# A change to a kernel

A Trainium2 kernel in raw Bass. Each change is traced through the code before it is run; then its result is given, and at the end why.

## The inputs

From the reference program:

~~~python
kernel_name = 'mk_flamingo_gated_d2_seqx_r8_6d8ba3'
~~~

The reference program's inputs, by name, type and shape:

~~~text
x: float32 [16, 128, 128]
ctx_1024: float32 [16, 77, 128]
g_xattn: float32 [2]
g_ffn: float32 [2]
L0_xattn_Wq: float32 [128, 128]
L0_xattn_bq: float32 [128]
L0_xattn_Wk: float32 [128, 128]
L0_xattn_bk: float32 [128]
L0_xattn_Wv: float32 [128, 128]
L0_xattn_bv: float32 [128]
L0_xattn_Wo: float32 [128, 128]
L0_xattn_bo: float32 [128]
L0_ffn_norm1_w: float32 [128]
L0_ffn_norm2_w: float32 [128]
L0_ffn_wq: float32 [128, 128]
L0_ffn_wk: float32 [128, 128]
L0_ffn_wv: float32 [128, 128]
L0_ffn_wo: float32 [128, 128]
L0_ffn_router_w: float32 [128, 8]
L0_ffn_sh_gate: float32 [128, 256]
L0_ffn_sh_up: float32 [128, 256]
L0_ffn_sh_down: float32 [256, 128]
L0_ffn_e_gate: float32 [8, 128, 256]
L0_ffn_e_up: float32 [8, 128, 256]
L0_ffn_e_down: float32 [8, 256, 128]
L1_xattn_w_sim: float32 [384]
L1_xattn_b_sim: float32 [1]
L1_xattn_W_qv: float32 [512, 128]
L1_xattn_b_qv: float32 [128]
L1_ffn_Wg: float32 [16, 128]
L1_ffn_We_gate: float32 [16, 64, 128]
L1_ffn_We_up: float32 [16, 64, 128]
L1_ffn_We_down: float32 [16, 128, 64]
L1_ffn_Ws_gate: float32 [256, 128]
L1_ffn_Ws_up: float32 [256, 128]
L1_ffn_Ws_down: float32 [128, 256]
L1_ffn_Wsg: float32 [1, 128]
~~~

## The kernel

This version passes the check below. Parts that the changes do not touch are left out, as marked.

~~~python
from contextlib import ExitStack
import concourse.bass as bass
from concourse import mybir
F32 = mybir.dt.float32
BF16 = mybir.dt.bfloat16
F32R = mybir.dt.float32r
I32 = mybir.dt.int32
U32 = mybir.dt.uint32
ALU = mybir.AluOpType
ACT = mybir.ActivationFunctionType
AX = mybir.AxisListType
P = 128
B = 16
D = 128
H = 16
DH = D // H
TC = 77
L = TC // H
NK = L * H
G = 4
GB = B // G
GT = GB * P
SCALE = float(DH) ** -0.5
LN_EPS = 1e-5
# ... lines 25 to 33 stand in the diff
PIECE = 32
LAG = 3
def build(nc, a, out):
    NC0 = E0 * F0 // P
    NC1 = E1 * F1 // P
    TURNS = [(0, 4), (4, 8), (8, 10)]
# ... lines 40 to 44 left out
    with ExitStack() as ctx:
# ... lines 46 to 49 left out
        PS = ctx.enter_context(nc.psum_tensor("PS", [P, 8, 512], F32))
        X = sb("X", [P, B, D])
        Z = sb("Z", [P, B, D])
        ctx_nat = sb("ctx_nat", [TC, B, D])
        ctx_t = sb("ctx_t", [P, B, TC])
        stats = sb("stats", [P, B, 6])
        mean, var, rstd, nmr, r2 = (sb(n, [P, B]) for n in ("mean", "var", "rstd", "nmr", "r2"))
        t_a, t_b, t_c = (sb(n, [P, B]) for n in ("t_a", "t_b", "t_c"))
        identf = sb("identf", [P, P])
        identb = sb("identb", [P, P], BF16)
        hmask = sb("hmask", [P, H])
# ... lines 61 to 64 left out
        bo_r = sb("bo_r", [P, D])
        bqv_r = sb("bqv_r", [P, D])
        tgb = sb("tgb", [P, D])
        bsim_c = sb("bsim_c", [P, 1])
        wqv = sb("wqv", [P, 4, D])
        wr0 = sb("wr0", [P, E0])
        wr1_nat = sb("wr1_nat", [E1 + 1, D])
# ... lines 72 to 75 left out
        XG = sb("XG", [P, GB, D])
        XGT = sb("XGT", [P, GT])
        HG1 = sb("HG1", [P, GB, D])
        work = [sb(f"work{k}", [P, GT]) for k in range(6)]
# ... lines 80 to 101 left out
        with ExitStack() as early:
            def sbe(name, shape, dt=F32):
                return early.enter_context(nc.sbuf_tensor(name, shape, dt))
            w_nat = sbe("w_nat", [P, 4, D])
            w_t = sbe("w_t", [P, 4, D])
            QA = work[0]
            KA4 = sbe("KA4", [P, GB, NK])
            VA4 = sbe("VA4", [P, GB, NK])
            V2 = work[1][:, 0:2 * D].rearrange("p (b d) -> p b d", b=2)
            mxA = sbe("mxA", [P, GB, H])
            PA = sbe("PA", [P, GB, L, H])
            PAT = work[2][:, 0:2 * P]
            wqkv = sbe("wqkv", [P, 3 * D])
            wo = sbe("wo", [P, D])
            XNB = [sbe(f"XNB{u}", [P, D]) for u in range(2)]
            XNT = [sbe(f"XNT{u}", [P, D]) for u in range(2)]
            T32 = sbe("T32", [P, 2, D])
            QS = [sbe(f"QS{u}", [P, H, SLOT], BF16) for u in range(2)]
            KS = [sbe(f"KS{u}", [P, H, SLOT], BF16) for u in range(2)]
            KT = [[sbe(f"KT{u}{v}", [P, H // 2, P], BF16) for v in range(2)] for u in range(2)]
# ... lines 122 to 132 stand in the diff
        W1H = [sb(f"W1H_{k}", [P, NC1 + 2, P], F32R) for k in KINDS]
        W1L = [sb(f"W1L_{k}", [P, NC1 + 2, P], F32R) for k in KINDS]
        WH, WL = [W0H, W1H], [W0L, W1L]
        BC, SG, HH = work[0:2], work[2:4], work[4:6]
        HHI = [sb(f"HHI{u}", [P, GT], F32R) for u in range(LAG)]
        HLO = [sb(f"HLO{u}", [P, GT], F32R) for u in range(LAG)]
# ... lines 139 to 148 left out
        def stage(name, **by):
            made = {}
            for eng, names in by.items():
                for n in names.split():
                    made[n] = sem(f"{name}_{n}")
                    at_one[eng].append(made[n])
            return made
        x_in, ctx_in, small_in, wa_in, wb_in, wr_in, wqv_in = (
            sem(n) for n in ("x_in", "ctx_in", "small_in", "wa_in", "wb_in", "wr_in", "wqv_in"))
        raw_in = [sem(f"raw_in{k}") for k in range(6)]
        halved = sem("halved")
        turn_ps, turn_hi, turn_lo = sem("turn_ps"), sem("turn_hi"), sem("turn_lo")
        consts, pool_c, dve_c = sem("consts"), sem("pool_c"), sem("dve_c")
        tg_ready, pre_ps, pre_sb = sem("tg_ready"), sem("pre_ps"), sem("pre_sb")
# ... lines 163 to 169 stand in the diff
        r_chain = [sem(f"r{m}_chain") for m in range(2)]
        m_sem = stage("m", pe="bc g u down yn", act="bc_sb silu hi yt", dve="hid lo yx x st", pool="scaled")
        c_sem = stage("c", pe="t s bt at bbt hq hc o", act="xt exp bexp at_sb hq_sb",
                      dve="xn e3 mx a bb bc hcr xh wb xu x", pool="cg xb")
        c_chain = sem("c_chain")
        ln_chain, m_ln = sem("ln_chain"), sem("m_ln")
# ... lines 176 to 181 left out
        def mixtures(eng, chunks, first_steps, matching):
# ... lines 183 to 187 left out
            with eng.Fori(0, G - 2) as i:
# ... lines 189 to 196 left out
        def is_last(g):
            return isinstance(g, int) and g == G - 1
# ... lines 199 to 203 left out
        def row(ap, n):
            return ap.rearrange("(a n) -> a n", a=1).broadcast_to([n, ap.shape[0]])
        def col(ap):
            return ap.rearrange("(n a) -> n a", a=1)
        @block.sync
        def _(sp):
            sp.dma_start(X[:], a["x"].rearrange("b s d -> s b d")).then_inc(x_in, 16)
            sp.dma_start(ctx_nat[:], a["ctx_1024"].rearrange("b s d -> s b d")).then_inc(ctx_in, 16)
            for i, n in enumerate(("Wq", "Wk", "Wv", "Wo")):
# ... lines 213 to 219 stand in the diff
                if k == 2:
                    sp.wait_ge(halved, 1)
                if n == "down":
                    sp.dma_start(r[:, 0:NC0, :], a["L0_ffn_e_down"].rearrange("e (c f) d -> f (e c) d", c=F0 // P)).then_inc(raw_in[k], 16)
                    sp.dma_start(r[:, NC0:NC0 + 2, :], a["L0_ffn_sh_down"].rearrange("(c f) d -> f c d", f=P)).then_inc(raw_in[k], 16)
                else:
                    sp.dma_start(r[:, 0:NC0, :].rearrange("d (e f) c -> d e (f c)", e=E0),
                                 a["L0_ffn_e_" + n].rearrange("e d f -> d e f")).then_inc(raw_in[k], 16)
                    sp.dma_start(r[:, NC0:NC0 + 2, :].rearrange("d a c -> d (a c)"), a["L0_ffn_sh_" + n]).then_inc(raw_in[k], 16)
            sp.dma_start(wr1_nat[0:E1, :], a["L1_ffn_Wg"]).then_inc(wr_in, 16)
            sp.dma_start(wr1_nat[E1:E1 + 1, :], a["L1_ffn_Wsg"]).then_inc(wr_in, 16)
            sp.dma_start(wqv[:], a["L1_xattn_W_qv"].rearrange("(k d) n -> d k n", d=D)).then_inc(wqv_in, 16)
            for k, n in enumerate(KINDS):
                r = raw[(k + 1) % 2]
                if k < 2:
                    sp.wait_ge(halved, k + 2)
                else:
                    sp.wait_ge(turn_ps, 3)
                if n == "down":
                    sp.dma_start(r[:, 0:NC1, :].rearrange("d c (a f) -> d (c a) f", a=2),
                                 a["L1_ffn_We_down"].rearrange("e d f -> d e f")).then_inc(raw_in[3 + k], 16)
                    sp.dma_start(r[:, NC1:NC1 + 2, :].rearrange("d a f -> d (a f)"), a["L1_ffn_Ws_down"]).then_inc(raw_in[3 + k], 16)
                else:
                    sp.dma_start(r[:, 0:NC1, :], a[f"L1_ffn_We_{n}"].rearrange("(c a) f d -> (a f) c d", a=2)).then_inc(raw_in[3 + k], 16)
                    sp.dma_start(r[:, NC1:NC1 + 2, :], a[f"L1_ffn_Ws_{n}"].rearrange("(c f) d -> f c d", f=P)).then_inc(raw_in[3 + k], 16)
            for g in range(G):
                sp.wait_ge(m_sem["x"], G + g + 2)
                sp.dma_start(out[g * GB:(g + 1) * GB].rearrange("b s d -> s b d"), X[:, g * GB:(g + 1) * GB, :]).then_inc(out_done, 16)
            sp.wait_ge(out_done, 16 * G)
        @block.gpsimd
        def _(pool):
            for s in at_one["pool"]:
                pool.sem_inc(s, 1)
            n = [0]
            def step(ins):
                n[0] += 1
                ins.then_inc(pool_c, 1)
                pool.wait_ge(pool_c, n[0])
            step(pool.memset(identf[:], 0.0))
            step(pool.affine_select(out=identf[:], in_=identf[:], compare_op=ALU.not_equal, fill=1.0, base=0,
                                    pattern=[[-1, P]], channel_multiplier=1))
            step(pool.tensor_copy(identb[:], identf[:]))
            step(pool.memset(hmask[:], 1.0))
            step(pool.affine_select(out=hmask[:], in_=hmask[:], compare_op=ALU.is_ge, fill=0.0, base=0,
# ... lines 264 to 270 stand in the diff
                step(pool.memset(KS[u][:].bitcast(F32), 0.0))
                pool.memset(KS[u][:, :, 48:50], 1.0)
                pool.memset(KT[u][0][:].bitcast(F32), 0.0)
                pool.memset(KT[u][1][:].bitcast(F32), 0.0)
            step(pool.memset(CS[:].bitcast(F32), 0.0))
# ... lines 276 to 279 left out
            step(pool.memset(sel1[:].bitcast(F32), 0.0))
            step(pool.tensor_copy(iota_e[:], iota_i[:]))
            for p in range(3):
                step(pool.affine_select(out=sel0[:], in_=sel0[:], compare_op=ALU.not_equal, fill=1.0,
                                        base=-PIECE * p, pattern=[[-1, E0], [0, P]], channel_multiplier=1))
                step(pool.affine_select(out=sel1[:, 0:NC1, :].rearrange("p c (a f) -> p c a f", a=2),
# ... lines 286 to 288 left out
                step(pool.affine_select(out=sel1[:, NC1, :], in_=sel1[:, NC1, :],
# ... lines 290 to 292 left out
            for k in range(3):
                pool.wait_ge(raw_in[k], 32)
                step(pool.tensor_copy(W0H[k][:], raw[k % 2][:]))
                pool.tensor_tensor(W0L[k][:], raw[k % 2][:], W0H[k][:].bitcast(F32), ALU.subtract).then_inc(halved, 1)
            with pool.Fori(0, B // 2) as i:
# ... lines 298 to 301 left out
            def low_tokens(m, g):
                pool.wait_ge(r_sem[m]["ht"], g * 2 + 3)
                at = bass.ds(g * GT, GT)
                pool.tensor_tensor(H2L[:, at], HT[m][side(m, g)][:], H2H[:, at].bitcast(F32), ALU.subtract).then_inc(r_sem[m]["low"], 1)
            for g in range(G):
                low_tokens(0, g)
            def chunks(m, g, inserts):
                n, per = NCH[m], MOE[m]["per"]
                base = g * n + OFF[m][0]
                for c in range(n):
                    if c < NSC[m]:
# ... lines 313 to 315 left out
                        pool.tensor_tensor(SG[c % 2][:], SG[c % 2][:], BC[e % 2][:], ALU.mult).then_inc(m_sem["scaled"], 1)
                    for f in inserts.get(c, ()):
                        f()
            def matching(g):
                def context(j):
                    pool.wait_ge(c_sem["hq"], g + 1)
                    pool.tensor_copy(CG[:, j:j + 2, :], ctx_nat[:, bass.ds(g * GB + j, 2), :]).then_inc(c_sem["cg"], 1)
                def bias(j):
                    pool.wait_ge(c_sem["xn"], g + 2)
                    Xg = X[:, bass.ds(g * GB + j, 2), :]
                    pool.tensor_tensor(Xg, Xg, tgb[:].unsqueeze(1).broadcast_to([P, 2, D]), ALU.add).then_inc(c_sem["xb"], 1)
# ... lines 327 to 330 left out
        def _(act):
            smalls = [(gates[:, 0:2], row(a["g_xattn"], P)), (gates[:, 2:4], row(a["g_ffn"], P)),
                      (bq_c[:], col(a["L0_xattn_bq"])), (bk_c[:], col(a["L0_xattn_bk"])), (bv_c[:], col(a["L0_xattn_bv"])),
                      (bo_r[:], row(a["L0_xattn_bo"], P)), (n1w[:], col(a["L0_ffn_norm1_w"])), (n2w[:], col(a["L0_ffn_norm2_w"])),
                      (w1_c[:], col(a["L1_xattn_w_sim"][0:D])), (w2s[:], col(a["L1_xattn_w_sim"][D:2 * D])),
                      (w3s[:], col(a["L1_xattn_w_sim"][2 * D:3 * D])), (bsim_c[:], row(a["L1_xattn_b_sim"], P)),
# ... lines 337 to 339 left out
            for s in at_one["act"]:
                act.sem_inc(s, 1)
# ... lines 342 to 344 left out
            act.activation(w_t[:].rearrange("p a b -> p (a b)"), PS[:, 0, :], ACT.Copy).then_inc(pre_sb, 1)
            for k in range(4):
                act.wait_ge(pre_ps, 2 + k)
                act.activation(ctx_t[:, 4 * k:4 * k + 4, :], PS[:, 1 + k, 0:4 * TC].rearrange("p (a b) -> p a b", a=4),
                               ACT.Copy).then_inc(pre_sb, 1)
            def attention_in(g):
                act.wait_ge(a_sem["t"], g + 2)
                act.wait_ge(a_sem["kv"], g + 1)
                act.activation(XGT[:], PS[:, 0, :], ACT.Copy).then_inc(a_sem["xt"], 1)
            def attention_out(g):
                act.wait_ge(a_sem["d"], g + 2)
                act.activation(PA[:], PA[:], ACT.Exp, scale=SCALE).then_inc(a_sem["e"], 1)
                act.wait_ge(a_sem["pt"], g + 2)
                act.wait_ge(a_sem["y"], g + 1)
                act.activation(PAT, PS[:, 5, 0:2 * P], ACT.Copy).then_inc(a_sem["pt_sb"], 1)
            attention_in(0)
            with act.Fori(0, G - 1) as g:
# ... lines 362 to 364 left out
            def slot(s, u0):
                def batch(k):
                    return s + k, (u0 + k) % 2
                def ok(k):
                    return not isinstance(s, int) or 0 <= s + k < B
# ... lines 370 to 378 stand in the diff
                if ok(3):
                    b, u = batch(3)
                    act.wait_ge(b_sem["t"], b + 2)
                    act.activation(XNT[u][:], PS[:, 4, 3 * D:4 * D], ACT.Copy, scale=n1w[:]).then_inc(b_sem["xt"], 1)
                if ok(0):
                    exp(0, 3)
                if ok(1):
                    b, u = batch(1)
                    act.wait_ge(b_sem["qm_t"], b + 2)
                    act.activation(QM[u][:].rearrange("p c s -> p (c s)"), PS[:, 5, :].bitcast(BF16), ACT.Copy).then_inc(b_sem["qm_sb"], 1)
                if ok(2):
# ... lines 390 to 399 stand in the diff
                    b, u = batch(3)
                    act.wait_ge(b_sem["t32"], b + 2)
                    if not (isinstance(b, int) and b < 2):
                        act.wait_ge(b_sem["qm_t"], b)
                    act.activation(QS[u][:, :, 0:24].rearrange("p h (c d) -> p h c d", c=3),
                                   T32[:, 0, :].rearrange("p (h d) -> p h d", h=H).unsqueeze(2).broadcast_to([P, H, 3, DH]),
                                   ACT.Copy).then_inc(b_sem["h"], 1)
                    act.activation(KS[u][:, :, 16:40].rearrange("p h (c d) -> p h c d", c=3),
# ... lines 408 to 419 stand in the diff
                if m == 1:
                    act.wait_ge(R["lg"], g + 1)
                    act.wait_ge(R["low"], g + 1)
                elif g >= 2:
                    act.wait_ge(R["lg"], g)
                    act.wait_ge(R["low"], g)
                scale = {"scale": n2w[:]} if m == 0 else {}
                act.activation(HT[m][side(m, g)][:], PS[:, RB[m][side(m, g)], :], ACT.Copy, **scale).then_inc(R["ht"], 1)
                act.activation(H2H[:, bass.ds(g * GT, GT)], PS[:, RB[m][side(m, g)], :], ACT.Copy, **scale).then_inc(R["ht"], 1)
# ... lines 429 to 433 left out
            act.activation(LG[:, :, 0:E0], LG[:, :, 0:E0], ACT.Exp).then_inc(R["e1"], 1)
            act.wait_ge(R["e2"], 2)
            act.activation(wsel[:, :, 1], wsel[:, :, 1], ACT.Exp).then_inc(R["e2"], 1)
            for k in range(2):
                act.wait_ge(R["ct"], k + 2)
                act.activation(CWT[:, k * 1024:(k + 1) * 1024], PS[:, 2 + k, :].bitcast(BF16), ACT.Copy).then_inc(R["ct_sb"], 1)
            S = m_sem
            def chunks(m, g, inserts):
                n, per = NCH[m], MOE[m]["per"]
                base = g * n + OFF[m][0]
                start = isinstance(g, int) and m == 0 and g == 0
                def leading(k):
# ... lines 446 to 448 left out
                    act.activation(HHI[turn_of(m, g, k)][:], HH[k % 2][:], ACT.Copy).then_inc(S["hi"], 1)
                for c in range(n):
                    if first_of_expert(m, c):
# ... lines 452 to 454 left out
                        act.activation(BC[e % 2][:], PS[:, 4, :], ACT.Copy).then_inc(S["bc_sb"], 1)
# ... lines 456 to 464 left out
            def out_t(m, g):
# ... lines 466 to 468 left out
                act.activation(YT[:], PS[:, 6, :], ACT.Copy).then_inc(S["yt"], 1)
            def turn(t):
                def go():
                    act.wait_ge(turn_ps, t + 1)
                    if t == 9:
                        act.activation(wr1[:], PS[:, TB[t % 2], 0:E1 + 1], ACT.Copy).then_inc(turn_hi, 1)
                    else:
                        c0, c1 = TURNS[t % 3]
                        act.activation(W1H[t // 3][:, c0:c1, :], PS[:, TB[t % 2], 0:(c1 - c0) * P].rearrange("p (c f) -> p c f", f=P),
                                       ACT.Copy).then_inc(turn_hi, 1)
                return go
            def matching(g):
                def xt():
                    act.wait_ge(c_sem["t"], g + 2)
                    act.wait_ge(c_sem["o"], g + 1)
                    act.activation(XGT[:], PS[:, 7, :], ACT.Copy).then_inc(c_sem["xt"], 1)
                def exps():
                    act.wait_ge(c_sem["mx"], g + 2)
                    for j in range(GB):
                        act.activation(AM[:, j, :], PS[:, 7, j * TC:(j + 1) * TC], ACT.Exp, bias=nmx[:, j:j + 1],
                                       accum_out=suma[:, j:j + 1]).then_inc(c_sem["exp"], 1)
                def bexp():
                    act.wait_ge(c_sem["bt"], g * 2 + 3)
                    act.activation(BB[0:GB, :], PS[0:GB, 5, 0:P], ACT.Exp, bias=bm[:], accum_out=bs[:, 0:1]).then_inc(c_sem["bexp"], 1)
                def at_sb():
                    act.wait_ge(c_sem["at"], g + 2)
                    act.activation(AMT, PS[0:TC, 7, :], ACT.Copy).then_inc(c_sem["at_sb"], 1)
                def hq_sb():
                    act.wait_ge(c_sem["hq"], g + 2)
                    act.activation(HQ, PS[:, 7, :], ACT.Copy).then_inc(c_sem["hq_sb"], 1)
                def rexp():
                    act.wait_ge(r_sem[1]["e1"], g * 2 + 2)
                    act.activation(LG[:, 0:GB, :], LG[:, 0:GB, :], ACT.Exp).then_inc(r_sem[1]["e1"], 1)
                def ct_sb():
                    act.wait_ge(r_sem[1]["ct"], g + 2)
                    act.activation(CWT[:, bass.ds(g * GT, GT)], PS[:, 5, 0:GT // 2].bitcast(BF16), ACT.Copy).then_inc(r_sem[1]["ct_sb"], 1)
# ... lines 505 to 511 left out
            act.activation(HHI[(every - 1) % LAG][:], HH[1][:], ACT.Copy).then_inc(S["hi"], 1)
            out_t(1, G)
        @block.vector
        def _(dve):
# ... lines 516 to 553 left out
            for s in at_one["dve"]:
                dve.sem_inc(s, 1)
# ... lines 556 to 567 left out
            def norm(g):
# ... lines 569 to 584 left out
            def values_out(g):
                dve.wait_ge(a_sem["v2"], g + 2)
                dve.wait_ge(a_sem["y"], g + 1)
                dve.tensor_tensor(V2, PS[:, 3, 0:2 * D].rearrange("p (b d) -> p b d", b=2),
                                  bo_r[:].unsqueeze(1).broadcast_to([P, 2, D]), ALU.add).then_inc(a_sem["v2_sb"], 1)
            def less_row_maximum(g):
# ... lines 591 to 593 left out
                A(dve.tensor_reduce(mxA[:], S4.rearrange("p (b l h) -> p b h l", b=GB, h=H), AX.X, ALU.max))
                dve.wait_ge(a_sem["pt"], g + 1)
                dve.tensor_tensor(PA[:], S4.rearrange("p (b l h) -> p b l h", b=GB, h=H),
                                  mxA[:].unsqueeze(2).broadcast_to([P, GB, L, H]), ALU.subtract).then_inc(a_sem["d"], 1)
            def probabilities(g):
                dve.wait_ge(a_sem["e"], g + 2)
                A(dve.tensor_reduce(mxA[:], PA[:].rearrange("p b l h -> p b h l"), AX.X, ALU.add))
                A(dve.reciprocal(mxA[:], mxA[:]))
                dve.tensor_tensor(PA[:], PA[:], mxA[:].unsqueeze(2).broadcast_to([P, GB, L, H]), ALU.mult).then_inc(a_sem["p"], 1)
            def attended(g):
                dve.wait_ge(a_sem["y"], g + 2)
                Xg = X[:, bass.ds(g * GB, GB), :]
                for u in range(2):
                    Xu = Xg.rearrange("p (k u) d -> p k u d", u=2)[:, :, u, :]
                    ins = dve.scalar_tensor_tensor(out=Xu, in0=PS[:, 6 + u, 0:2 * D].rearrange("p (b d) -> p b d", b=2),
                                                   scalar=tg[:, 0:1], in1=Xu, op0=ALU.mult, op1=ALU.add)
# ... lines 610 to 614 left out
            norm(0)
            queries_keys_values(0)
            values_out(0)
            with dve.Fori(0, G - 1) as g:
                norm(g + 1)
# ... lines 620 to 630 left out
            lnc(dve.tensor_tensor(t_a[:], rstd[:], rstd[:], ALU.mult))
            lnc(dve.tensor_tensor(t_c[:], t_a[:], var[:], ALU.mult))
            rsqrt(r2[:], t_c[:], RMS_EPS)
            PER = 6
            Bc = Chain(b_chain, PER)
            def slot(s, u0):
                def batch(k):
                    return s + k, (u0 + k) % 2
                def ok(k):
                    return not isinstance(s, int) or 0 <= s + k < B
                def rowmax(k, j):
                    b, u = batch(k)
# ... lines 643 to 645 left out
                if ok(1):
# ... lines 647 to 649 left out
                    b, u = batch(1)
                    dve.wait_ge(b_sem["max"], b * 4 + 5)
                    dve.wait_ge(b_sem["q_t"], b + 2)
# ... lines 653 to 655 left out
                if ok(2):
                    b, u = batch(2)
                    Bc.begin(b)
                    dve.wait_ge(b_sem["h"], b * 2 + 3)
                    q, k = T32[:, 0, :].rearrange("p (h d) -> p h d", h=H), T32[:, 1, :].rearrange("p (h d) -> p h d", h=H)
                    Bc(dve.tensor_tensor(q, q, QS[u][:, :, 0:8], ALU.subtract), 1)
                    Bc(dve.tensor_tensor(k, k, KS[u][:, :, 16:24], ALU.subtract), 1)
                    Bc(dve.tensor_copy(QS[u][:, :, 32:48].rearrange("p h (c d) -> p h c d", c=2),
                                       q.unsqueeze(2).broadcast_to([P, H, 2, DH])), 1)
                    Bc(dve.tensor_copy(KS[u][:].rearrange("p h (c d) -> p h c d", c=2)[:, :, :, 8:16],
                                       k.unsqueeze(2).broadcast_to([P, H, 2, DH])), 1)
                    Bc(dve.memset(QS[u][:, :, 48:50], 0.0), 1)
                    Bc(dve.tensor_tensor(QS[u][:, :, 24:32], q, QS[u][:, :, 32:40], ALU.subtract), 1)
                    dve.tensor_tensor(KS[u][:, :, 0:8], k, KS[u][:, :, 8:16], ALU.subtract).then_inc(b_sem["split"], 1)
                    Bc.end()
                if ok(3):
                    b, u = batch(3)
                    dve.wait_ge(b_sem["qkv"], b + 2)
                    if not (isinstance(b, int) and b == 0):
# ... lines 675 to 682 stand in the diff
                    dve.wait_ge(b_sem["k_t"], b + 2)
                    src = PS[:, 6, :].bitcast(BF16)
                    dve.tensor_copy(KT[u][0][0:64].rearrange("p c s -> p (c s)"), src[0:64, :])
# ... lines 686 to 697 stand in the diff
                        dve.wait_ge(b_sem["t"], b)
                        dve.wait_ge(b_sem["z0"], b)
                    normalise(XNB[u][:], b).then_inc(b_sem["xn"], 1)
                if ok(2):
                    rowmax(2, 0)
                if ok(0):
                    b, u = batch(0)
                    dve.wait_ge(b_sem["wo"], b + 2)
                    dve.wait_ge(b_sem["z0"], b + 2)
                    dve.tensor_tensor(Z[:, b, :], PS[:, 7, 360:488], Z[:, b, :], ALU.add).then_inc(b_sem["z"], 1)
# ... lines 708 to 719 stand in the diff
            lnc(dve.tensor_tensor(t_c[:], t_c[:], var[:], ALU.add))
            rsqrt(r2[:], t_c[:], RMS_EPS)
            def less_maximum(m, C, nb):
                R, E = r_sem[m], (E0, E1)[m]
                EW = E + m
                LGb, LGm, tb = LG[:, 0:nb, 0:EW], LG[:, 0:nb, 0:E], first(t_b, nb)
                wide = tb.unsqueeze(2).broadcast_to([P, nb, E])
                C(dve.tensor_copy(LGb, PS[:, LB[m], 0:nb * EW].rearrange("p (b e) -> p b e", b=nb)))
                C(dve.tensor_reduce(tb, LGm, AX.X, ALU.max))
                if m == 1:
                    C(dve.tensor_scalar(LG[:, 0:nb, E1:E1 + 1], LG[:, 0:nb, E1:E1 + 1], -1.0, None, ALU.mult))
                dve.tensor_tensor(LGm, LGm, wide, ALU.subtract).then_inc(R["e1"], 1)
            def two_largest(m, g, C, nb):
                R, E = r_sem[m], (E0, E1)[m]
                EW = E + m
                LGm, PRm, tb = LG[:, 0:nb, 0:E], PR[:, 0:nb, 0:E], first(t_b, nb)
                wide = tb.unsqueeze(2).broadcast_to([P, nb, E])
                dve.wait_ge(R["e1"], g * 2 + 3)
                C(dve.tensor_reduce(tb, LGm, AX.X, ALU.add))
                C(dve.reciprocal(tb, tb))
                C(dve.tensor_tensor(PRm, LGm, wide, ALU.mult))
# ... lines 741 to 749 left out
            def weights_of_two(m, g, C, nb):
                R, E = r_sem[m], (E0, E1)[m]
                tb = first(t_b, nb)
                w0, w1, p0, p1 = wsel[:, 0:nb, 0], wsel[:, 0:nb, 1], top[:, 0:nb, 0], top[:, 0:nb, 1]
                if m == 0:
# ... lines 755 to 757 left out
                    C(dve.reciprocal(w0, tb))
                    C(dve.tensor_tensor(w1, w1, w0, ALU.mult))
                else:
                    C(dve.tensor_tensor(tb, p0, p1, ALU.add))
                    C(dve.reciprocal(tb, tb))
                    C(dve.tensor_tensor(w0, p0, tb, ALU.mult))
                    C(dve.tensor_tensor(w1, p1, tb, ALU.mult))
                dve.wait_ge(consts, 2)
                io = iota_e[:, 0:E].unsqueeze(1).broadcast_to([P, nb, E])
                cm, ct = comb[:, 0:nb, 0:E], combt[:, 0:nb, 0:E]
                C(dve.tensor_tensor(cm, io, topf[:, 0:nb, 0:1].broadcast_to([P, nb, E]), ALU.is_equal))
                C(dve.tensor_tensor(cm, cm, wsel[:, 0:nb, 0:1].broadcast_to([P, nb, E]), ALU.mult))
                C(dve.tensor_tensor(ct, io, topf[:, 0:nb, 1:2].broadcast_to([P, nb, E]), ALU.is_equal))
                C(dve.tensor_tensor(ct, ct, wsel[:, 0:nb, 1:2].broadcast_to([P, nb, E]), ALU.mult))
                C(dve.tensor_tensor(cm, cm, ct, ALU.add))
            def in_pieces(m, g, C, nb):
                R, E = r_sem[m], (E0, E1)[m]
                EW = E + m
                if m == 1:
                    sg = comb[:, 0:nb, E1:E1 + 1]
                    C(dve.tensor_scalar(sg, LG[:, 0:nb, E1:E1 + 1], 1.0, None, ALU.add))
                    C(dve.reciprocal(sg, sg))
                dve.wait_ge(R["ct"], g + 1)
# ... lines 781 to 791 left out
            for g in range(G):
                if g >= 2:
                    dve.wait_ge(R["t"], g)
                for j in range(GB):
                    b = g * GB + j
                    ins = dve.tensor_scalar(HG[0][g % 2][:, j, :], Z[:, b, :], r2[:, bass.ds(b, 1)], None, ALU.mult)
# ... lines 798 to 806 left out
            def chunks(m, g, inserts):
# ... lines 808 to 816 left out
                for c in range(n):
# ... lines 818 to 824 left out
                    dve.tensor_tensor(HH[c % 2][:], PS[:, 2 + c % 2, :], SG[c % 2][:], ALU.mult).then_inc(S["hid"], 1)
# ... lines 826 to 831 left out
            def ffn_input(g):
                Xg = X[:, g * GB:(g + 1) * GB, :]
                dve.scalar_tensor_tensor(out=Xg, in0=Z[:, g * GB:(g + 1) * GB, :], scalar=tg[:, 2:3], in1=Xg,
                                         op0=ALU.mult, op1=ALU.add).then_inc(S["yx"], 1)
            def residual(m, g):
# ... lines 837 to 840 left out
                at = (g - 1) * GB if not (m == 1 and of_first) else (G - 1) * GB
                Xg = X[:, bass.ds(at, GB), :]
                dve.scalar_tensor_tensor(out=Xg, in0=PS[:, 7, :].rearrange("p (b d) -> p b d", b=GB),
                                         scalar=tg[:, 2:3] if of_first else tg[:, 3:4], in1=Xg,
                                         op0=ALU.mult, op1=ALU.add).then_inc(S["x"], 1)
                if of_first:
# ... lines 847 to 850 left out
                    ins.then_inc(S["st"], 1)
# ... lines 852 to 861 left out
            def matching(g):
# ... lines 863 to 867 left out
                def norm_a(i=g):
                    dve.wait_ge(S["st"], 1 + (min(i + 1, G) if isinstance(i, int) else i + 1))
# ... lines 870 to 878 left out
                def e3():
                    dve.wait_ge(c_sem["xt"], g + 2)
                    dve.wait_ge(c_sem["s"], g + 1)
                    dve.wait_ge(c_sem["o"], g + 1)
                    dve.tensor_scalar(E3T[:], XGT[:], w3s[:], w2s[:], ALU.mult, ALU.add).then_inc(c_sem["e3"], 1)
# ... lines 884 to 893 left out
                def soft():
                    dve.wait_ge(c_sem["exp"], g * GB + GB + 1)
                    CC(dve.reciprocal(rca[:], suma[:]))
                    dve.tensor_tensor(AM, AM, rca[:].unsqueeze(2).broadcast_to([P, GB, TC]), ALU.mult).then_inc(c_sem["a"], 1)
                    dve.wait_ge(c_sem["bexp"], g + 2)
                    CC(dve.reciprocal(bs[:, 1:2], bs[:, 0:1]))
                    dve.tensor_scalar(BB[0:GB, :], BB[0:GB, :], bs[:, 1:2], None, ALU.mult).then_inc(c_sem["bb"], 1)
# ... lines 901 to 904 left out
                def product():
                    dve.wait_ge(c_sem["hq_sb"], g + 2)
                    dve.tensor_tensor(XH[:], PS[:, 7, :], XGT[:], ALU.mult).then_inc(c_sem["xh"], 1)
                def weights():
# ... lines 909 to 911 left out
                    for j in range(GB):
                        ins = dve.scalar_tensor_tensor(out=WB[:, j, :], in0=wqv[:, 3, :], scalar=HC[:, j:j + 1], in1=wqv[:, 0, :],
                                                       op0=ALU.mult, op1=ALU.add)
                    ins.then_inc(c_sem["wb"], 1)
                def update():
                    dve.wait_ge(c_sem["o"], g + 2)
                    dve.wait_ge(c_sem["xb"], g * 2 + 3)
                    Xg = X[:, bass.ds(g * GB, GB), :]
                    dve.scalar_tensor_tensor(out=Xg, in0=PS[:, 5, :].rearrange("p (b d) -> p b d", b=GB), scalar=tg[:, 1:2],
                                             in1=Xg, op0=ALU.mult, op1=ALU.add).then_inc(c_sem["xu"], 1)
# ... lines 922 to 945 left out
            dve.wait_ge(S["down"], every - LAG + 1)
            t = (every - 1) % LAG
            dve.tensor_tensor(HLO[t][:], HH[1][:], HHI[t][:].bitcast(F32), ALU.subtract).then_inc(S["lo"], 1)
            residual(1, G)
        @block.tensor
# ... lines 951 to 956 stand in the diff
                ins = pe.transpose(PS[:, 0, i * D:(i + 1) * D], w_nat[:, i, :], identf[:])
            ins.then_inc(pre_ps, 1)
            pe.wait_ge(ctx_in, 16)
            for k in range(4):
                for j in range(4):
                    ins = pe.transpose(PS[:, 1 + k, j * TC:(j + 1) * TC], ctx_nat[:, 4 * k + j, :], identf[0:TC, 0:TC])
                ins.then_inc(pre_ps, 1)
            pe.wait_ge(pre_sb, 5)
            def turn_and_project(g):
                pe.wait_ge(a_sem["xn"], g + 2)
                pe.wait_ge(a_sem["xt"], g + 1)
                for j in range(GB):
                    ins = pe.transpose(PS[:, 0, j * P:(j + 1) * P], XG[:, j, :], identf[:])
                ins.then_inc(a_sem["t"], 1)
                pe.wait_ge(a_sem["xt"], g + 2)
                pe.wait_ge(a_sem["qkv_sb"], g + 1)
                pe.matmul(PS[:, 1, :], w_t[:, 0, :], XGT[:], start=True, stop=True)
                keys = ctx_t[:, bass.ds(g * GB, GB), 0:NK]
                pe.matmul(PS[:, 2, 0:GB * NK], w_t[:, 1, :], keys, start=True, stop=True)
                pe.matmul(PS[:, 2, GB * NK:2 * GB * NK], w_t[:, 2, :], keys, start=True, stop=True).then_inc(a_sem["kv"], 1)
            def project_values(g):
                pe.wait_ge(a_sem["qkv_sb"], g + 2)
                pe.wait_ge(a_sem["v2_sb"], g + 1)
                for j in range(2):
                    ins = pe.matmul(PS[:, 3, j * D:(j + 1) * D], VA4[:, 2 * j:2 * j + 2, :].rearrange("p b k -> p (b k)"), w_t[:, 3, :],
# ... lines 982 to 989 left out
            def turn_probabilities(g):
                pe.wait_ge(a_sem["p"], g + 2)
                pe.wait_ge(a_sem["pt_sb"], g + 1)
                for j in range(2):
                    ins = pe.transpose(PS[:, 5, j * P:(j + 1) * P], PA[:, 2 * j:2 * j + 2, :, :].rearrange("p b l h -> p (b l h)"),
                                       identf[:])
                ins.then_inc(a_sem["pt"], 1)
            def attend(g):
# ... lines 998 to 1000 left out
                for j in range(GB):
                    k, r = j // 2, slice(NK * (j % 2), NK * (j % 2 + 1))
                    ins = pe.matmul(PS[:, 6 + j % 2, k * D:(k + 1) * D], PAT[r, k * P:(k + 1) * P], V2[r, k, :], start=True, stop=True)
# ... lines 1004 to 1006 left out
            with pe.Fori(0, G - 1) as g:
                strided_scores(g)
                turn_and_project(g + 1)
                turn_probabilities(g)
                attend(g)
                project_values(g + 1)
            strided_scores(G - 1)
# ... lines 1014 to 1020 stand in the diff
                def ok(k):
                    return not isinstance(s, int) or 0 <= s + k < B
                def scores(k, j):
                    b, u = batch(k)
                    if j == 0:
                        pe.wait_ge(b_sem["k_sb"], b + 2)
                        pe.wait_ge(b_sem["q_sb"], b + 2)
                    if not (isinstance(b, int) and 4 * b + j < 2):
# ... lines 1029 to 1033 left out
                def scores_t(k, j):
                    b, u = batch(k)
                    if j == 0:
                        pe.wait_ge(b_sem["qm_sb"], b + 2)
                    if not (isinstance(b, int) and 4 * b + j < 2):
                        pe.wait_ge(b_sem["exp"], b * 4 + (j - 1) + 1)
                    for h in range(4 * j, 4 * j + 4):
# ... lines 1041 to 1055 stand in the diff
                                           source[:, 2 * c:2 * c + 2, :].rearrange("p h d -> p (h d)"), identb[:])
                    ins.then_inc(signal, 1)
                if ok(1):
# ... lines 1059 to 1065 stand in the diff
                    if not (isinstance(b, int) and b == 0):
                        pe.wait_ge(b_sem["xt"], b + 1)
                        pe.wait_ge(b_sem["v"], b + 1)
                    pe.transpose(PS[:, 4, 3 * D:4 * D], XNB[u][:], identf[:]).then_inc(b_sem["t"], 1)
                if ok(1):
# ... lines 1071 to 1077 stand in the diff
                    pe.matmul(PS[:, 4, 0:3 * D], XNT[u][:], wqkv[:], start=True, stop=True).then_inc(b_sem["qkv"], 1)
                if ok(0):
                    scores_t(0, 3)
                if ok(1):
                    b, u = batch(1)
# ... lines 1083 to 1090 stand in the diff
                    if not (isinstance(b, int) and b == 0):
                        pe.wait_ge(b_sem["k_sb"], b + 1)
                    turn(KS[u], 6, b_sem["k_t"])
                    if not (isinstance(b, int) and b == 0):
# ... lines 1095 to 1121 stand in the diff
                for j in range(GB):
                    ins = pe.matmul(PS[:, LB[m], bass.ds((at + j) * EW, EW)], HT[m][side(m, g)][:, j * P:(j + 1) * P], w[:], start=True, stop=True)
                ins.then_inc(R["lg"], 1)
            def turn_tokens(m, g):
                R = r_sem[m]
                pe.wait_ge(R["h"], g + 2)
# ... lines 1128 to 1131 left out
                for j in range(GB):
                    ins = pe.transpose(PS[:, RB[m][side(m, g)], j * P:(j + 1) * P], HG[m][side(m, g)][:, j, :], identf[:])
# ... lines 1134 to 1142 left out
            for b in range(B):
                ins = pe.transpose(PS[:, 2 + b // 8, :].bitcast(BF16)[:, (b % 8) * P:(b % 8 + 1) * P], CS[:, b, :], identb[:])
                if b % 8 == 7:
                    ins.then_inc(r_sem[0]["ct"], 1)
            pe.wait_ge(r_sem[0]["ct_sb"], 3)
# ... lines 1148 to 1161 left out
            def turn_out(q):
                pe.wait_ge(S["yt"], q + 1)
                pe.wait_ge(S["x"], q)
                if not isinstance(q, int):
# ... lines 1166 to 1168 left out
                if isinstance(q, int) and q == 5:
                    pe.wait_ge(c_sem["exp"], G * GB + 1)
                for j in range(GB):
                    ins = pe.transpose(PS[:, 7, j * P:(j + 1) * P], YT[:, j * P:(j + 1) * P], identf[:])
                ins.then_inc(S["yn"], 1)
            def chunks(m, g, inserts):
                n, per = NCH[m], MOE[m]["per"]
                base = g * n + OFF[m][0]
                start = isinstance(g, int) and m == 0 and g == 0
                q = g + m * G
                xh, xl = H2H[:, bass.ds(g * GT, GT)], H2L[:, bass.ds(g * GT, GT)]
                before = 0 if m == 1 and isinstance(g, int) and g == 0 else m
                if m == 1:
                    pe.wait_ge(r_sem[1]["low"], g + 2)
                    pe.wait_ge(r_sem[1]["ct_sb"], g + 2)
                for c in range(n):
                    if first_of_expert(m, c):
                        e = c // per
                        pe.wait_ge(S["bc_sb"], g * NBC[m] + OFF[m][2] + e + 1)
                        pe.matmul(PS[:, 4, :], SEL[m][:, e, :], CWT[:, bass.ds(g * GT, GT)], start=True, stop=True).then_inc(S["bc"], 1)
# ... lines 1189 to 1202 left out
            def turn(t):
                def go():
                    bank = TB[t % 2]
                    if t == 9:
                        pe.wait_ge(turn_lo, 8)
                        pe.transpose(PS[:, bank, 0:E1 + 1], wr1_nat[:], identf[0:E1 + 1, 0:E1 + 1]).then_inc(turn_ps, 1)
# ... lines 1209 to 1220 left out
            def matching(g):
# ... lines 1222 to 1226 left out
                def sims():
                    pe.wait_ge(c_sem["e3"], g + 2)
                    pe.wait_ge(c_sem["xt"], g + 2)
# ... lines 1230 to 1233 left out
                def bts():
                    pe.wait_ge(c_sem["mx"], g + 2)
                    pe.transpose(PS[0:GB, 5, 0:P], bt[:], identf[:]).then_inc(c_sem["bt"], 1)
                def ats():
# ... lines 1238 to 1242 left out
                    ins.then_inc(c_sem["at"], 1)
                def bbts():
                    pe.wait_ge(c_sem["bb"], g + 2)
                    pe.transpose(PS[:, 5, P:2 * P], BB[:], identf[:]).then_inc(c_sem["bbt"], 1)
# ... lines 1247 to 1252 left out
                def hcs():
                    pe.wait_ge(c_sem["bc"], g + 2)
                    pe.wait_ge(r_sem[1]["ct_sb"], g + 1)
# ... lines 1256 to 1267 left out
                def ct():
# ... lines 1269 to 1273 left out
                    ins.then_inc(r_sem[1]["ct"], 1)
# ... lines 1275 to 1303 left out
~~~

## The check

Each version is built for the chip and then run in the instruction-level simulator with its race detector on. The run must end, and the outputs must be finite and agree with the reference within bounds. A version can fail by a data race, a semaphore race, a deadlock, NaN or inf, wrong values, a read of memory that it has not written, or a refusal by the build. The simulator fills memory that was never written with NaN and refuses most reads of bytes that still belong to an earlier tile. The race detector takes semaphore waits and drains, with what follows from them, as order. Queue order serves between TensorE's matmuls and transposes, except in the row-tile case below; on another engine it does not order a compute instruction's write after an earlier compute instruction's read, whatever the distance. It also counts as data races, when nothing orders them, two engines on one PSUM bank and 32-partition quadrant, reads included; two matmuls from different row tiles of one tiling mode into one bank and quadrant; and two Pool instructions in which different Q7 cores both read or both write the same 16 partitions, the cores being counted from each operand's start partition. A wait on an engine's compute instruction covers its earlier compute instructions. Most reads of SBUF or PSUM bytes last written under another tensor's name are refused, padding included.

## Change 1, to the kernel above

~~~diff
--- before.py
+++ after.py
@@ -25,9 +25,10 @@
 RMS_EPS = 1e-6
 RSQRT_SEED = float(0x5F3759DF)
 SLOT = 64
-VW = 9
-PV_N = 96
-VA_W = VW * (H - 1) + PV_N
+RING = 4
+COL = 32
+HB = 4
+VZ_W = HB * (P + DH)
 E0, F0 = 8, 256
 E1, F1 = 16, 64
 KINDS = ("gate", "up", "down")
@@ -122,11 +123,11 @@
             QT = sbe("QT", [P, H // 2, P], BF16)
             QM = [sbe(f"QM{u}", [P, H // 2, P], BF16) for u in range(2)]
             nmax = sbe("nmax", [P, H])
-            EX = work[3:5]
-            VA = sbe("VA", [P, B, VA_W])[:]
-            rden = sbe("rden", [P, H])
-            CN = sbe("CN", [P, H, DH])
-            CT = sbe("CT", [P, D])
+            EX = [sbe(f"EX{j}", [P, HB * P]) for j in range(HB)]
+            VZ = [sbe(f"VZ{v}", [P, VZ_W]) for v in range(RING)]
+            ones = sbe("ones", [P, HB, COL])
+            RDT = sbe("RDT", [P, P])
+            CT = sbe("CT", [P, P])
         H2H = sb("H2H", [P, B * P], F32R)
         H2L = sb("H2L", [P, B * P], F32R)
         CWT = sb("CWT", [P, B * P], BF16)
@@ -163,7 +164,7 @@
         out_done = sem("out_done")
         a_sem = stage("a", pe="t kv v2 s pt y", act="xt e pt_sb", dve="xn qkv_sb v2_sb d p x")
         a_chain = sem("a_chain")
-        b_sem = stage("b", pe="t qkv k_t q_t s qm_t st pv ct wo", act="xt h q_sb qm_sb exp ct_sb",
+        b_sem = stage("b", pe="t qkv k_t q_t s qm_t st pv wo", act="xt h q_sb qm_sb exp",
                       dve="xn t32 v split k_sb max m norm z zs", pool="z0")
         b_chain = sem("b_chain")
         r_sem = [stage(f"r{m}", pe="t lg ct", act="ht ct_sb", dve="h e1 e2 cs", pool="low") for m in range(2)]
@@ -213,7 +214,10 @@
                 sp.dma_start(w_nat[:, i, :], a["L0_xattn_" + n]).then_inc(wa_in, 16)
             for i, n in enumerate(("wq", "wk", "wv")):
                 sp.dma_start(wqkv[:, i * D:(i + 1) * D], a["L0_ffn_" + n]).then_inc(wb_in, 16)
-            sp.dma_start(wo[:], a["L0_ffn_wo"]).then_inc(wb_in, 16)
+            for j in range(HB):
+                for c in range(HB):
+                    at, head = COL * j + DH * c, HB * c + j
+                    sp.dma_start(wo[at:at + DH, :], a["L0_ffn_wo"][DH * head:DH * head + DH, :]).then_inc(wb_in, 16)
             sp.dma_start(wr0[:], a["L0_ffn_router_w"]).then_inc(wr_in, 16)
             for k, n in enumerate(KINDS):
                 r = raw[k % 2]
@@ -264,7 +268,11 @@
                                     pattern=[[-DH, H]], channel_multiplier=1))
             step(pool.affine_select(out=hmask[:], in_=hmask[:], compare_op=ALU.is_ge, fill=0.0, base=DH - 1,
                                     pattern=[[DH, H]], channel_multiplier=-1))
-            pool.memset(VA, 1.0)
+            for v in range(RING):
+                pool.memset(VZ[v][:], 0.0)
+            step(pool.memset(ones[:], 0.0))
+            for c in range(HB):
+                pool.memset(ones[:, c, DH * c:DH * c + DH], 1.0)
             pool.memset(BB[:], 0.0)
             for u in range(2):
                 pool.memset(QS[u][:].bitcast(F32), 0.0)
@@ -370,9 +378,9 @@
                 def exp(k, j):
                     b, u = batch(k)
                     act.wait_ge(b_sem["st"], b * 4 + (j + 1) + 1)
-                    if not (isinstance(b, int) and 4 * b + j < 2):
-                        act.wait_ge(b_sem["pv"], b * 4 + (j - 1) + 1)
-                    act.activation(EX[j % 2][:], PS[:, 2 + j % 2, :], ACT.Exp, scale=SCALE).then_inc(b_sem["exp"], 1)
+                    if not (isinstance(b, int) and b == 0):
+                        act.wait_ge(b_sem["pv"], HB + (b - 1) * 4 + j + 1)
+                    act.activation(EX[j][:], PS[:, 2 + j % 2, :], ACT.Exp, scale=SCALE).then_inc(b_sem["exp"], 1)
                 if ok(0):
                     exp(0, 1)
                     exp(0, 2)
@@ -390,10 +398,6 @@
                     b, u = batch(2)
                     act.wait_ge(b_sem["q_t"], b + 2)
                     act.activation(QT[:].rearrange("p c s -> p (c s)"), PS[:, 5, :].bitcast(BF16), ACT.Copy).then_inc(b_sem["q_sb"], 1)
-                if ok(0):
-                    b, u = batch(0)
-                    act.wait_ge(b_sem["ct"], b + 2)
-                    act.activation(CT[:], PS[:, 7, 232:360], ACT.Copy).then_inc(b_sem["ct_sb"], 1)
                 if ok(1):
                     exp(1, 0)
                 if ok(3):
@@ -408,12 +412,12 @@
                                    T32[:, 1, :].rearrange("p (h d) -> p h d", h=H).unsqueeze(2).broadcast_to([P, H, 3, DH]),
                                    ACT.Copy).then_inc(b_sem["h"], 1)
             for s in range(-4, 0):
-                slot(s, s % 2)
-            with act.Fori(0, (B - 4) // 2) as i:
-                for u in range(2):
-                    slot(i * 2 + u, u)
+                slot(s, s % RING)
+            with act.Fori(0, (B - 4) // RING) as i:
+                for u in range(RING):
+                    slot(i * RING + u, u)
             for s in range(B - 4, B):
-                slot(s, s % 2)
+                slot(s, s % RING)
             def turned_tokens(m, g):
                 R = r_sem[m]
                 act.wait_ge(R["t"], g + 2)
@@ -675,8 +679,11 @@
                         dve.wait_ge(b_sem["split"], b + 1)
                     dve.tensor_scalar(T32[:], PS[:, 4, 0:2 * D].rearrange("p (a d) -> p a d", a=2), r2[:, bass.ds(b, 1)], None,
                                       ALU.mult).then_inc(b_sem["t32"], 1)
-                    dve.tensor_scalar(VA[:, b, 0:VW * H].rearrange("p (h d) -> p h d", h=H)[:, :, 0:DH],
-                                      PS[:, 4, 2 * D:3 * D].rearrange("p (h d) -> p h d", h=H), r2[:, bass.ds(b, 1)], None,
+                    if not (isinstance(b, int) and b < RING):
+                        dve.wait_ge(b_sem["pv"], HB + (b - RING) * 4 + 4)
+                    blocks = VZ[(u0 + 3) % RING][:].rearrange("p (c x) -> p c x", c=HB)[:, :, 0:P]
+                    dve.tensor_scalar(blocks.rearrange("p c (j y) -> p c j y", j=HB)[:, :, :, 0:DH],
+                                      PS[:, 4, 2 * D:3 * D].rearrange("p (c j d) -> p c j d", c=HB, j=HB), r2[:, bass.ds(b, 1)], None,
                                       ALU.mult).then_inc(b_sem["v"], 1)
                 if ok(2):
                     b, u = batch(2)
@@ -686,12 +693,12 @@
                     dve.tensor_copy(KT[u][1][64:128].rearrange("p c s -> p (c s)"), src[64:128, :]).then_inc(b_sem["k_sb"], 1)
                 if ok(0):
                     b, u = batch(0)
-                    O = PS[:, 7, 0:VW * H].rearrange("p (h d) -> p h d", h=H)
-                    dve.wait_ge(b_sem["pv"], b * 4 + 5)
-                    dve.reciprocal(rden[:], O[:, :, DH]).then_inc(b_sem["norm"], 1)
+                    dve.wait_ge(b_sem["pv"], HB + b * 4 + 4)
+                    dve.reciprocal(RDT[:], PS[:, 7, P:2 * P]).then_inc(b_sem["norm"], 1)
                     dve.wait_ge(b_sem["norm"], b * 2 + 2)
-                    dve.tensor_tensor(CN[:], O[:, :, 0:DH], rden[:].unsqueeze(2).broadcast_to([P, H, DH]),
-                                      ALU.mult).then_inc(b_sem["norm"], 1)
+                    if not (isinstance(b, int) and b == 0):
+                        dve.wait_ge(b_sem["wo"], b + 1)
+                    dve.tensor_tensor(CT[:], PS[:, 7, 0:P], RDT[:], ALU.mult).then_inc(b_sem["norm"], 1)
                 if ok(4):
                     b, u = batch(4)
                     if not (isinstance(b, int) and b < 2):
@@ -708,12 +715,12 @@
                     dve.wait_ge(b_sem["z"], b + 2)
                     dve.bn_stats(stats[:, b, :], Z[:, b, :]).then_inc(b_sem["zs"], 1)
             for s in range(-4, 0):
-                slot(s, s % 2)
-            with dve.Fori(0, (B - 4) // 2) as i:
-                for u in range(2):
-                    slot(i * 2 + u, u)
+                slot(s, s % RING)
+            with dve.Fori(0, (B - 4) // RING) as i:
+                for u in range(RING):
+                    slot(i * RING + u, u)
             for s in range(B - 4, B):
-                slot(s, s % 2)
+                slot(s, s % RING)
             dve.wait_ge(b_sem["zs"], B + 1)
             moments()
             lnc(dve.tensor_tensor(t_c[:], mean[:], mean[:], ALU.mult))
@@ -951,6 +958,7 @@
         def _(pe):
             for s in at_one["pe"]:
                 pe.sem_inc(s, 1)
+            pe.sem_inc(b_sem["pv"], HB - 1)
             pe.wait_ge(consts, 1)
             pe.wait_ge(wa_in, 16 * 4)
             for i in range(4):
@@ -1014,7 +1022,7 @@
             turn_probabilities(G - 1)
             attend(G - 1)
             pe.wait_ge(a_sem["x"], G + 1)
-            pe.wait_ge(wb_in, 16 * 4)
+            pe.wait_ge(wb_in, 16 * (3 + HB * HB))
             def slot(s, u0):
                 def batch(k):
                     return s + k, (u0 + k) % 2
@@ -1041,15 +1049,20 @@
                         ins = pe.matmul(PS[:, 2 + j % 2, (h % 4) * P:(h % 4 + 1) * P], KT[u][h % 2][:, h // 2, :], QM[u][:, h // 2, :],
                                         start=True, stop=True)
                     ins.then_inc(b_sem["st"], 1)
-                def values(j):
+                def values():
                     b, u = batch(0)
-                    pe.wait_ge(b_sem["exp"], b * 4 + (j + 1) + 1)
-                    if j == 0 and not (isinstance(b, int) and b == 0):
+                    if not (isinstance(b, int) and b == 0):
                         pe.wait_ge(b_sem["z"], b + 1)
-                    for h in range(4 * j, 4 * j + 4):
-                        ins = pe.matmul(PS[:, 7, VW * h:VW * h + PV_N], EX[j % 2][:, (h % 4) * P:(h % 4 + 1) * P],
-                                        VA[:, b, VW * h:VW * h + PV_N], start=True, stop=True)
-                    ins.then_inc(b_sem["pv"], 1)
+                    for j in range(HB):
+                        pe.wait_ge(b_sem["exp"], b * 4 + (j + 1) + 1)
+                        for i in range(HB):
+                            pe.matmul(PS[COL * i:COL * i + COL, 7, 0:P], VZ[u0 % RING][:, P * j + COL * i:P * j + COL * i + COL],
+                                      EX[j][:, i * P:(i + 1) * P], start=(j == 0), stop=(j == HB - 1))
+                    for j in range(HB):
+                        for i in range(HB):
+                            ins = pe.matmul(PS[COL * i:COL * i + COL, 7, P:2 * P], ones[:, j, :],
+                                            EX[j][:, i * P:(i + 1) * P], start=(j == 0), stop=(j == HB - 1))
+                        ins.then_inc(b_sem["pv"], 1)
                 def turn(source, bank, signal):
                     for c in range(H // 2):
                         ins = pe.transpose(PS[:, bank, :].bitcast(BF16)[:, c * P:(c + 1) * P],
@@ -1059,7 +1072,6 @@
                     scores(1, 2)
                 if ok(0):
                     scores_t(0, 1)
-                    values(0)
                 if ok(3):
                     b, u = batch(3)
                     pe.wait_ge(b_sem["xn"], b + 2)
@@ -1071,7 +1083,6 @@
                     scores(1, 3)
                 if ok(0):
                     scores_t(0, 2)
-                    values(1)
                 if ok(3):
                     b, u = batch(3)
                     pe.wait_ge(b_sem["xt"], b + 2)
@@ -1083,8 +1094,6 @@
                     pe.wait_ge(b_sem["m"], b * 2 + 3)
                     pe.wait_ge(b_sem["q_sb"], b + 2)
                     turn(QS[u], 5, b_sem["qm_t"])
-                if ok(0):
-                    values(2)
                 if ok(2):
                     b, u = batch(2)
                     pe.wait_ge(b_sem["split"], b + 2)
@@ -1095,27 +1104,23 @@
                         pe.wait_ge(b_sem["qm_sb"], b + 1)
                     turn(QS[u], 5, b_sem["q_t"])
                 if ok(0):
-                    values(3)
+                    values()
                 if ok(2):
                     scores(2, 0)
                     scores(2, 1)
-                if ok(0):
-                    b, u = batch(0)
-                    pe.wait_ge(b_sem["norm"], b * 2 + 3)
-                    pe.transpose(PS[:, 7, 232:360], CN[:].rearrange("p h d -> p (h d)"), identf[:]).then_inc(b_sem["ct"], 1)
                 if ok(1):
                     scores_t(1, 0)
                 if ok(0):
                     b, u = batch(0)
-                    pe.wait_ge(b_sem["ct_sb"], b + 2)
+                    pe.wait_ge(b_sem["norm"], b * 2 + 3)
                     pe.matmul(PS[:, 7, 360:488], CT[:], wo[:], start=True, stop=True).then_inc(b_sem["wo"], 1)
             for s in range(-4, 0):
-                slot(s, s % 2)
-            with pe.Fori(0, (B - 4) // 2) as i:
-                for u in range(2):
-                    slot(i * 2 + u, u)
+                slot(s, s % RING)
+            with pe.Fori(0, (B - 4) // RING) as i:
+                for u in range(RING):
+                    slot(i * RING + u, u)
             for s in range(B - 4, B):
-                slot(s, s % 2)
+                slot(s, s % RING)
             def logits(m, g, at):
                 R, EW, w = r_sem[m], (E0, E1 + 1)[m], (wr0, wr1)[m]
                 pe.wait_ge(R["ht"], g * 2 + 3)
~~~

### Trace

1. Hunks in order.
 - Constants: RING=4, COL=32, HB=4, VZ_W=544 replace VW, PV_N, VA_W.
 - Buffers: EX becomes four early tensors; VZ[4], ones and RDT are new; CT stays [P,P]; VA, rden and CN go.
 - Stage "b" loses `ct` and `ct_sb`.
 - SP: `wo` arrives in 16 DMAs with permuted rows on `wb_in`.
 - Pool: memsets of VZ and ones.
 - ACT: exp waits on `pv` anew and writes EX[j]; the CT copy goes; loops unroll by 4.
 - DVE: the V write goes into VZ with a `pv` wait; RDT and CT come from bank 7 with a `wo` wait.
 - PE: `pv` gets 3 more; the `wb_in` wait grows; `values()` runs once per batch on column tiles; the CN transpose goes; `wo` waits on `norm`.

2. Is the value layout right? DVE puts V head 4c+j at column 136c+32j+d of VZ, since x is 544/4 = 136. The matmul (j,i) takes VZ columns 128j+32i to +32, with EX[j] block i, which is head 4j+i from `scores_t`. That head lies at 136j+32i, offset 8j in the window. The neighbours i±1 lie at 8j±32, outside for j up to 3 (24−32+8 = 0). The previous c ends at 8j−32 at the nearest, and the next c begins at 8j+40. The last block ends at 408+96+8 = 512, within 544. So row 32i+8j+d gets head 4j+i, and other rows get zeros.

3. Denominator: `ones[:, c, DH * c:DH * c + DH]` makes lhsT j nonzero only in columns 8j to 8j+8, so bank 7 columns 128:256 hold the sum for the same head in the same row. The wo loop has at=32j+8c and head=4c+j; renaming gives row 32i+8j from head 4j+i. The three agree. `CT` is then features by queries, which is the lhsT that the wo matmul needs, so the dropped transpose is not missed.

4. Do the written bits survive? Each i writes partitions 32i to 32i+32, one quadrant, at a legal start of 0/32/64/96. The Trainium skill's PSUM page says `first_mm` clears the bank only on the quadrants written, so j=0 at i=1 leaves quadrant 0 alone. The ones group starts after all value groups have ended; it clears bits, not the finished data in 0:128. The wo matmul at 360:488 starts after both reads. All these matmuls use 128 rows, so no two row tiles share the bank. Accumulation holds.

5. `pv` counts. The at_one loop gives 1 and `pe.sem_inc(b_sem["pv"], HB - 1)` gives 3, so the base is 4; batch b ends at 4+4(b+1) = 8+4b. DVE's norm waits for `HB + b * 4 + 4`, equal. exp (b,j) waits for 4+4(b−1)+j+1, which is ones group j of batch b−1, the last reader of EX[j]. First loop trip, b=0 symbolic: thresholds are 2, 3 and 4, met by the base. Middle, b=5, j=0: 21, against batch 4's range of 21 to 24. Last, b=15, j=3: 64, which is 8+56. All increments come from PE in order, so no wait mixes producers.

6. VZ reuse. Slot s writes VZ[(u0+3)%4] for b=s+3 and reads VZ[u0%4] for b=s; u0 is s mod 4 in prologue (−4%4=0), loop (12/4 = 3 trips) and epilogue. DVE waits for 4+(b−4)·4+4, all of batch b−4. At b=3 symbolic it is 4, the base. The buffer parity (u0+k)%2 is unchanged by u0 mod 4.

7. Does PE see V before reading VZ? `values()` waits only on z and exp. In slot s PE has already done `pe.wait_ge(b_sem["v"], b + 1)` with b=s+3, covering batch s+2. For s=13 to 15 that block is absent; batch 15's V is written in DVE slot 12, and `values()` at s=15 waits for z≥16, DVE's slot 14, which is later on the same engine and covers it. Batches 13 and 14 were covered by the wait at s=12 (16 = batches 0 to 14).

8. CT and RDT. CT written for b waits for wo≥b+1, the matmul of b−1. RDT is overwritten by the next reciprocal; DVE has by then waited in the z step for `wo` of b−1, and PE issued that after norm 2(b−1)+3, so the earlier read is ordered. The read of RDT follows norm≥2b+2.

9. Bank 7 sharing. `values()` for b waits for z≥b+1, so DVE has finished z of b−1. DVE reads after the full `pv`; PE writes wo after `norm`; DVE reads after `wo`. In the slots ACT no longer touches bank 7. Banks 2 and 3 keep their exp and st waits, and the old `pv` wait was not what guarded them.

10. Deadlock: could moving all values late close a cycle? exp(0,1) to exp(0,3) need st and the previous batch's pv only; PE issues scores_t(0,1..3) earlier in the slot. The turns before values need DVE split and m, which DVE issues before norm. DVE's V wait concerns slot s−1. exp(1,0) needs ones group 0 of slot s, issued by PE before scores_t(1,0). After values, scores(2,*) need k_sb and q_sb, issued ahead of norm and without pv; wo then needs norm. No cycle appears.

11. Initialisation. The zeroing of ones is stepped before the ones writes. Later steps on KS and CS follow them all, and no consts increment shows in the Pool lines before that, so the `consts` wait that opens PE comes after these memsets; the increment itself is left out. DVE's V write follows `qkv` from PE. VZ is zeroed over all 544 columns, and EX, RDT and CT are written whole. `wb_in`: 3+16 transfers of 16 give 304, as waited.

12. Space and later owners. The early set grows from 15,872 to 18,432 B in the changed tensors and reaches about 53 KB; the tensors laid over it, H2H to HLO, need 63,488 B, so the peak does not grow. W1L and HHI fall on EX, VZ, ones, RDT and CT; HHI's ACT write waits on `hid` from DVE, behind z and thus behind PE's `wo`. The lines writing W1L are left out.

13. Operands: V's output is partition plus three free steps (136, 32, 1); PSUM inputs are one per DVE instruction. Both are legal.

14. Weighed: no fault was found. The riskiest access is PE's read of VZ without its own wait, closed by the `v` wait in the transpose block and by z at the end. The forecast is a pass; unseen early ordering lines are the residual risk.

Verdict before the run: it passes the check (chance of passing: 85 in 100).

### Result

The version passed the check.

## Why change 1 passed

A near version failed with a data race:

~~~text
PsumBankConflict: PSUM bank conflict (core 0): PE WRITE(PS) and the earlier DVE READ(PS) both use PSUM bank 7, partitions 0-31, and nothing orders them: the earlier instruction is DVE instruction #490 and engine PE is only synchronized with DVE instructions through #489.
Prior Instruction I-2950 : DVE TensorTensor wait:S[b_z0]>=16 out=[dt.float32@Z_set+1792:[[2048, 128], [1, 128]]] in=[dt.float32@PS_set+3944:[[4096, 128], [1, 128]], dt.float32@Z_set+1792:[[2048, 128], [1, 128]]] op=AluOpType.add  update:S[b_z]++1
[cut]
~~~

From that version to this one:

~~~diff
--- before.py
+++ after.py
@@ -1053,5 +1053,5 @@
                     b, u = batch(0)
                     if not (isinstance(b, int) and b == 0):
-                        pe.wait_ge(b_sem["norm"], b * 2 + 1)
+                        pe.wait_ge(b_sem["z"], b + 1)
                     for j in range(HB):
                         pe.wait_ge(b_sem["exp"], b * 4 + (j + 1) + 1)
~~~

The easiest place to break is PSUM bank 7 at the start of `values()`, where PE overwrites columns 0:128 while DVE may still read columns 360:488. The deciding rule is stated in the check and in the Trainium skill's PSUM page: two engines may not access one bank and quadrant at once, even at disjoint columns.

`pe.wait_ge(b_sem["z"], b + 1)` keeps it right. `z` starts at 1 and rises once per batch, so the wait covers the Z add of batch b−1, the last bank-7 read there.

The near version waited for `norm` at `b * 2 + 1`: both `norm` increments of batch b−1, not its later Z add. Its message names DVE #490 reading `PS_set+3944` = 7·512+360, with `Z_set+1792` = 14·128 and `b_z0>=16` = 14+2: batch 14's Z add. The PE side is cut; likely it is batch 15's first value matmul, on partitions 0-31.

Earlier slots were likely covered by accident: through s = 13, PE's `split` wait at `b + 2` follows an instruction that DVE issues after the previous Z add. At s = 15 `ok(1)` to `ok(3)` are false, and only `z` remains.

On a chip. No chip run of this version is shown, and a pass in the simulator leaves that open.

The trace in hindsight. Step 9 decided it: "`values()` for b waits for z≥b+1, so DVE has finished z of b−1", which is the order the near version lost. Recounted and confirmed: `pv` ends at 8+4b, `wb_in` is 16·19 = 304, `z`≥16 at s=15 covers batches 0 to 14, and the early set is 53,568 B against 63,488 B. Step 14 chose the VZ read as the riskiest access, while the run that failed concerned bank 7. Step 11 rested on the left-out `consts` increment, and step 12 on the left-out W1L lines and on a `hid` wait before the HHI write that is not printed either. Step 12 also omits W1H: by the printed sizes EX starts at byte 35,136 of the early set and W1H ends at 35,840, so its last 704 B fall on EX[0]. The pass settles these for the simulator only.

To carry over. When one PSUM bank holds several results per iteration, make the next iteration's first PE write wait on the last reader's semaphore, and test it in the final trips, where waits of neighbouring pipeline stages drop out.
